# A change to a kernel

A Trainium2 kernel in raw Bass. Each change is traced through the code before it is run; then its result is given, and at the end why.

## The inputs

From the reference program:

~~~python
kernel_name = 'mk_vit_tower_d1_tok_img2048_r4_e84625'
_drawn_inputs = setup_inputs
def setup_inputs(seed: int=0):
    np.random.seed(seed)
    _w = jnp.asarray
    def _rec_inputs():
        import jax
        import jax.numpy as jnp
        _rk = jax.random.key(seed)
        x = -0.00178296 + 0.498989 * jax.random.normal(jax.random.fold_in(_rk, 1), (32, 256, 64, 2), jnp.float32)
        return x
    x = _rec_inputs()
    def _L0_tok_setup():
        import jax, jax.numpy as jnp
        import numpy as np
        H, N, CCH, LLEN = (256, 64, 1, 512)
        key = jax.random.key(seed)
        k1, k2 = jax.random.split(key, 2)
        log_dt = jax.random.uniform(k1, (H,), jnp.float32, float(np.log(0.001)), float(np.log(0.1)))
        C = 0.5 * jax.random.normal(k2, (CCH, H, N, 2), jnp.float32)
        log_w_real = jnp.full((H, N), float(np.log(0.5)), jnp.float32)
        w_imag = jnp.broadcast_to(np.pi * jnp.arange(N, dtype=jnp.float32), (H, N)) + jnp.zeros((H, N), jnp.float32)
        return {'C': C, 'log_dt': log_dt, 'log_w_real': log_w_real, 'w_imag': w_imag, 'L': LLEN}
    _L0_tok_all = _L0_tok_setup()
    _L0_tok_in = {k: v for k, v in _L0_tok_all.items() if k in ('log_dt', 'log_w_real', 'w_imag')}
    del _L0_tok_all
    def _L0_attn_setup():
        import jax, jax.numpy as jnp
        import numpy as np
        key = jax.random.key(seed)
        B, C, N = (8, 64, 512)
        x = jax.random.normal(key, (B, C, N), dtype=jnp.float32)
        return {'x': x}
    _L0_attn_all = _L0_attn_setup()
    _L0_attn_in = {k: v for k, v in _L0_attn_all.items() if k in ()}
    del _L0_attn_all
    def _L0_ffn_setup():
        import jax, jax.numpy as jnp
        import numpy as np
        B, S, D, E, FF, TOPK = (4, 512, 512, 8, 128, 2)
        key = jax.random.key(seed)
        k0, k1, k2, k3, k4 = jax.random.split(key, 5)
        x = jax.random.normal(k0, (B, S, D), dtype=jnp.float32)
        router_w = jax.random.normal(k1, (E, D), dtype=jnp.float32) * 0.02
        w1 = jax.random.normal(k2, (E, D, FF), dtype=jnp.float32) * 0.02
        w2 = jax.random.normal(k3, (E, FF, D), dtype=jnp.float32) * 0.02
        w3 = jax.random.normal(k4, (E, D, FF), dtype=jnp.float32) * 0.02
        return {'x': x, 'router_w': router_w, 'w1': w1, 'w2': w2, 'w3': w3}
    _L0_ffn_all = _L0_ffn_setup()
    _L0_ffn_in = {k: v for k, v in _L0_ffn_all.items() if k in ('router_w', 'w1', 'w2', 'w3')}
    del _L0_ffn_all
    return {'x': x, 'L0_tok_log_dt': _L0_tok_in['log_dt'], 'L0_tok_log_w_real': _L0_tok_in['log_w_real'], 'L0_tok_w_imag': _L0_tok_in['w_imag'], 'L0_ffn_router_w': _L0_ffn_in['router_w'], 'L0_ffn_w1': _L0_ffn_in['w1'], 'L0_ffn_w2': _L0_ffn_in['w2'], 'L0_ffn_w3': _L0_ffn_in['w3']}
def setup_inputs(seed=0):
    import zlib
    import numpy as np
    out = dict(_drawn_inputs(seed))
    spreads = {'L0_tok_log_w_real': (-0.6931471824645996, 0.2)}
    factors = {'L0_ffn_router_w': 3.686, 'L0_ffn_w1': 3.312, 'L0_ffn_w2': 3.242, 'L0_ffn_w3': 3.251}
    for name, (base, spread) in spreads.items():
        noise = np.random.default_rng([zlib.crc32(name.encode()), seed]).standard_normal(out[name].shape)
        drawn = base * np.exp(spread * noise) if base else spread * noise
        out[name] = jnp.asarray(drawn.astype(out[name].dtype))
    for name, factor in factors.items():
        out[name] = (out[name] * factor).astype(out[name].dtype)
    return out
~~~

## The kernel

This version passes the check below. Parts that the changes do not touch are left out, as marked.

~~~python
import math
import concourse.bass as bass
from concourse import mybir
from contextlib import ExitStack
F32 = mybir.dt.float32
BF16 = mybir.dt.bfloat16
F16 = mybir.dt.float16
I32 = mybir.dt.int32
U32 = mybir.dt.uint32
ALU = mybir.AluOpType
ACT = mybir.ActivationFunctionType
AX_X = mybir.AxisListType.X
P = 128
FINE = 128
FINE_LO = 16
EPS = 1e-5
DMA = 16
TURN = 6.2831850
HALF_TURN = 3.1415925
ROUND = 12582912.0
LOG2E = 1.0 / math.log(2.0)
TWO_PI = 2.0 * math.pi
LN2_PARTS = (0.693359375, math.log(2.0) - 0.693359375)
TWO_PI_PARTS = (6.28125, 1.9340515136718750e-3, TWO_PI - 6.28125 - 1.9340515136718750e-3)
TAYLOR = [1.0 / math.factorial(k) for k in range(7, 0, -1)]
HALVINGS = 6
EXPM1_LOW = -32.0
GROUP = 8
class Chain:
    def __init__(self, engine, semaphore, start=0):
        self.engine, self.semaphore, self.start, self.count = engine, semaphore, start, 0
    def step(self, instruction, held=None):
        self.count += 1
        instruction.then_inc(self.semaphore, 1)
        self.engine.wait_ge(self.semaphore, self.start + self.count)
        if held is not None:
            self.engine.sem_inc(held, 1)
def transpose(nc, out, in_, ident, start=True, stop=True):
    return nc.tensor.matmul(out, in_, ident, is_transpose=True, start=start, stop=stop, skip_group_check=True)
def build_tables(nc, D, T, sem):
    H = D["log_dt"].shape[0]
    N = D["w_imag"].shape[0]
    M = T["coarse_a"].shape[1] + 1
    POWERS = [a0 for a0 in range(FINE_LO)] + [FINE_LO * a1 for a1 in range(FINE // FINE_LO)] \
        + [FINE * m for m in range(1, M)]
    HI0 = FINE_LO
    CO0 = HI0 + FINE // FINE_LO
    ALL = len(POWERS)
    inputs_here = sem("inputs_here")
    consts_set = sem("consts_set")
    pool_chain = sem("pool_chain")
    v_chain = sem("v_chain")
    re_ready = sem("re_ready")
    angle_ready = sem("angle_ready")
    decay_ready = sem("decay_ready")
    lo_turns = sem("lo_turns")
    hi_turns = sem("hi_turns")
    sines_ready = sem("sines_ready")
    waves_ready = sem("waves_ready")
    abs_ready = sem("abs_ready")
    hi_scaled = sem("hi_scaled")
    with nc.Block() as block:
        @block.sync
        def _(sp):
            sp.dma_start(T["logs"][:, 0:H],
                         D["log_dt"].rearrange("(a h) -> a h", a=1).to_broadcast([P, H])).then_inc(inputs_here, DMA)
            for half in range(2):
                rows = slice(half * N, (half + 1) * N)
                sp.dma_start(T["w_imag"][rows, :], D["w_imag"][:, :]).then_inc(inputs_here, DMA)
                sp.dma_start(T["decay"][rows, :], D["log_w_real"][:, :]).then_inc(inputs_here, DMA)
            sp.dma_start(T["router_t"][:], D["router_t"].rearrange("(k p) e -> p k e", p=P)).then_inc(inputs_here, DMA)
        @block.gpsimd
        def _(pool):
            G = nc.gpsimd
            chain = Chain(pool, pool_chain)
            chain.step(G.memset(T["ident"][:], 0.0))
            chain.step(G.affine_select(out=T["ident"][:], in_=T["ident"][:], compare_op=ALU.not_equal, fill=1.0,
                                       base=0, pattern=[[-1, P]], channel_multiplier=1))
            chain.step(G.iota(T["ids_int"][:], pattern=[[1, T["expert_ids"].shape[1]]], base=0, channel_multiplier=0))
            G.tensor_copy(T["ident_b"][:], T["ident"][:]).then_inc(consts_set, 1)
            G.tensor_copy(T["ident16"][:], T["ident"][:]).then_inc(consts_set, 1)
            pool.wait_ge(inputs_here, 6 * DMA)
            rest = T["router_t"][:]
            for part in range(3):
                now = T["router_parts"][:, :, part, :]
                chain.step(G.tensor_copy(now, rest))
                if part < 2:
                    chain.step(G.tensor_tensor(rest, rest, now, ALU.subtract))
            G.tensor_copy(T["expert_ids"][:], T["ids_int"][:]).then_inc(consts_set, 1)
            G.memset(T["minus_half"][:], -0.5).then_inc(consts_set, 1)
            G.memset(T["quarter"][:], 0.5 * HALF_TURN).then_inc(consts_set, 1)
            pool.wait_ge(waves_ready, 1)
            hi = slice(HI0, CO0)
            G.tensor_tensor(T["cosine"][:, hi, :], T["cosine"][:, hi, :], T["size"][:, hi, :], ALU.mult)
            G.tensor_tensor(T["frac"][:, hi, :], T["frac"][:, hi, :], T["size"][:, hi, :], ALU.mult).then_inc(hi_scaled, 1)
            co = slice(CO0, ALL)
            G.tensor_tensor(T["coarse_a"][:], T["cosine"][:, co, :], T["size"][:, co, :], ALU.mult)
            G.tensor_tensor(T["coarse_b"][:], T["frac"][:, co, :], T["size"][:, co, :], ALU.mult).then_inc(consts_set, 1)
            pool.wait_ge(consts_set, 6)
            G.tensor_scalar(T["coarse_b"][0:N, :, :], T["coarse_b"][0:N, :, :], -1.0, None, ALU.mult)
            pool.wait_ge(waves_ready, 2)
            G.tensor_tensor(T["lo_cos"][:], T["cosine"][:, 0:FINE_LO, :], T["size"][:, 0:FINE_LO, :], ALU.mult)\
                .then_inc(consts_set, 1)
        @block.vector
        def _(dve):
            V = nc.vector
            step = Chain(dve, v_chain).step
            def horner(q, r):
                step(V.tensor_scalar(q, r, TAYLOR[0], None, ALU.mult))
                for c in TAYLOR[1:]:
                    step(V.scalar_tensor_tensor(out=q, in0=q, scalar=c, in1=r, op0=ALU.add, op1=ALU.mult))
            dve.wait_ge(inputs_here, 6 * DMA)
            x, k, r, dt, ki = (T[n][:] for n in ("logs", "k", "r", "dt", "ki"))
            step(V.tensor_scalar(k, x, LOG2E, ROUND, ALU.mult, ALU.add))
            step(V.tensor_scalar(k, k, ROUND, -126.0, ALU.subtract, ALU.max))
            step(V.tensor_scalar(k, k, 127.0, None, ALU.min))
            step(V.scalar_tensor_tensor(out=r, in0=k, scalar=-LN2_PARTS[0], in1=x, op0=ALU.mult, op1=ALU.add))
            step(V.scalar_tensor_tensor(out=r, in0=k, scalar=-LN2_PARTS[1], in1=r, op0=ALU.mult, op1=ALU.add))
# ... lines 119 to 121 left out
            step(V.scalar_tensor_tensor(out=dt, in0=dt, scalar=1.0, in1=ki.bitcast(F32), op0=ALU.add, op1=ALU.mult))
            re, im, wi, decay, rad, turns = (T[n][:] for n in ("re", "im", "w_imag", "decay", "rad", "turns"))
            step(V.tensor_tensor(im, wi, dt, ALU.mult))
            step(V.tensor_scalar(k, im, 1.0 / TWO_PI, ROUND, ALU.mult, ALU.add))
# ... lines 126 to 141 left out
                    last = V.scalar_tensor_tensor(out=T["frac"][:, i, :], in0=turns, scalar=float(POWERS[i]),
                                                  in1=T["whole"][:, i, :], op0=ALU.mult, op1=ALU.subtract)
# ... lines 144 to 161 left out
            step(V.tensor_tensor(t, er, decay, ALU.mult))
            step(V.tensor_tensor(gr, gr, t, ALU.subtract))
            step(V.tensor_tensor(gi, ei, decay, ALU.mult))
            step(V.tensor_tensor(t, er, wi, ALU.mult))
            step(V.tensor_tensor(gi, gi, t, ALU.add))
            lo, hi = slice(0, N), slice(N, P)
            vr, vi = T["vr"], T["vi"]
            step(V.scalar_tensor_tensor(out=vr[lo, :], in0=gr[lo, :], scalar=2.0, in1=d[lo, :], op0=ALU.mult, op1=ALU.mult))
            step(V.scalar_tensor_tensor(out=vi[lo, :], in0=gi[lo, :], scalar=-2.0, in1=d[lo, :], op0=ALU.mult, op1=ALU.mult))
            step(V.scalar_tensor_tensor(out=vr[hi, :], in0=gi[hi, :], scalar=2.0, in1=d[hi, :], op0=ALU.mult, op1=ALU.mult))
            step(V.scalar_tensor_tensor(out=vi[hi, :], in0=gr[hi, :], scalar=2.0, in1=d[hi, :], op0=ALU.mult, op1=ALU.mult))
            dve.wait_ge(waves_ready, 2)
            step(V.tensor_tensor(T["lo_sin"][:], T["frac"][:, 0:HI0, :], T["size"][:, 0:HI0, :], ALU.mult))
            dve.wait_ge(hi_scaled, 1)
            a, b, u = T["hi_a"][:], T["hi_b"][:], T["size"][:, HI0:CO0, :]
            co, si = T["cosine"][:, HI0:CO0, :], T["frac"][:, HI0:CO0, :]
            vrb = vr[:].unsqueeze(1).to_broadcast([P, CO0 - HI0, H])
            vib = vi[:].unsqueeze(1).to_broadcast([P, CO0 - HI0, H])
            step(V.tensor_tensor(a, co, vrb, ALU.mult))
            step(V.tensor_tensor(u, si, vib, ALU.mult))
            step(V.tensor_tensor(a, a, u, ALU.subtract))
            step(V.tensor_tensor(b, co, vib, ALU.mult))
            step(V.tensor_tensor(u, si, vrb, ALU.mult))
            step(V.scalar_tensor_tensor(out=b, in0=b, scalar=-1.0, in1=u, op0=ALU.mult, op1=ALU.subtract))
        @block.scalar
        def _(act):
            S = nc.scalar
            act.wait_ge(inputs_here, 6 * DMA)
            S.activation(T["decay"][:], T["decay"][:], ACT.Exp).then_inc(decay_ready, 1)
            act.wait_ge(re_ready, 1)
            for i in range(ALL):
                S.activation(T["size"][:, i, :], T["re"][:], ACT.Exp, scale=float(POWERS[i]))
            act.wait_ge(angle_ready, 1)
            S.activation(T["s"][:], T["rad"][:], ACT.Sin)
            S.activation(T["sh"][:], T["rad"][:], ACT.Sin, scale=0.5).then_inc(sines_ready, 1)
            act.wait_ge(consts_set, 5)
            for n, (turns, part) in enumerate(((hi_turns, slice(HI0, ALL)), (lo_turns, slice(0, HI0)))):
                act.wait_ge(turns, 1)
                S.activation(T["cosine"][:, part, :], T["frac"][:, part, :], ACT.Abs).then_inc(abs_ready, 1)
                act.wait_ge(abs_ready, n + 1)
                S.activation(T["frac"][:, part, :], T["frac"][:, part, :], ACT.Sin, scale=TURN)
                S.activation(T["cosine"][:, part, :], T["cosine"][:, part, :], ACT.Sin, scale=-TURN,
                             bias=T["quarter"][:, 0:1]).then_inc(waves_ready, 1)
def mix_tokens(nc, D, T, W, PS, sem):
    H = D["log_dt"].shape[0]
    N = D["w_imag"].shape[0]
    M = T["coarse_a"].shape[1] + 1
    B = D["c"].shape[3]
    GROUPS = H // GROUP
    HALF = GROUP // 2
    A1 = FINE // FINE_LO
    c_here = [sem(f"c_here{p}") for p in range(2)]
    c_copied = sem("c_copied")
    q_part_ready = sem("q_part_ready")
    p_part_ready = sem("p_part_ready")
    q_first = sem("q_first")
    p_first = sem("p_first")
    q_ready = sem("q_ready")
# ... lines 220 to 222 left out
    def c_count(g, p):
        return (g - p) * 2 * DMA + 4 * DMA
    def fine(table, q):
        return T[table][:, :, bass.ds(q * HALF, HALF)].rearrange("p a h -> p h a")
    def low(table, q):
        return fine(table, q).unsqueeze(2).to_broadcast([P, HALF, A1, FINE_LO])
    def high(table, q):
        return fine(table, q).unsqueeze(3).to_broadcast([P, HALF, A1, FINE_LO])
    def coarse(table, g):
        return T[table][:, :, bass.ds(g * GROUP, GROUP)].unsqueeze(3).to_broadcast([P, M - 1, GROUP, B])
    def over_steps(c):
        return c.unsqueeze(1).to_broadcast([P, M - 1, GROUP, B])
    with nc.Block() as block:
        @block.sync
        def _(sp):
            def load(g, p):
                for half in range(2):
                    rows = slice(half * N, (half + 1) * N)
                    for exchanged in range(2):
                        sp.dma_start(W["c"][p][rows, exchanged, :, :], D["c"][half ^ exchanged, :, bass.ds(g * GROUP, GROUP), :]).then_inc(c_here[p], DMA)
            load(0, 0)
            load(1, 1)
            with sp.Fori(1, GROUPS // 2) as i:
                for p in range(2):
                    for readers in (p_first, p_part_ready, c_copied):
                        sp.wait_ge(readers, 2 * i + p - 1)
                    load(2 * i + p, p)
        @block.gpsimd
        def _(pool):
            G = nc.gpsimd
            def p_part(g, p, first):
                pool.wait_ge(c_here[p], c_count(g, p))
                if not first:
                    pool.wait_ge(p_ready, g)
                G.tensor_tensor(W["p_part"][:], coarse("coarse_b", g), over_steps(W["c"][p][:, 1, :, :]), ALU.mult)\
                    .then_inc(p_part_ready, 1)
            def q_parts(g, first):
                for s in range(2):
                    q = 2 * g + s
                    if not first:
                        pool.wait_ge(q_ready, q - 1)
                    G.tensor_tensor(W["q_part"][s][:], high("hi_b", q), low("lo_sin", q), ALU.mult)\
                        .then_inc(q_part_ready, 1)
            p_part(0, 0, True)
            q_parts(0, True)
            with pool.Fori(0, GROUPS // 2 - 1) as i:
                for p in range(2):
                    p_part(2 * i + p + 1, 1 - p, False)
                    q_parts(2 * i + p + 1, False)
            p_part(GROUPS - 1, 1, False)
            q_parts(GROUPS - 1, False)
        @block.scalar
        def _(act):
            S = nc.scalar
            def copy_c(g, p, first):
                act.wait_ge(c_here[p], c_count(g, p))
                if not first:
                    act.wait_ge(products_ready, 2 * (g - 1))
                S.activation(W["p"][p][:, 0, :, :], W["c"][p][:, 0, :, :], ACT.Copy).then_inc(c_copied, 1)
            def store(g, p):
                for s in range(2):
                    q = 2 * g + s
                    act.wait_ge(products_ready, q + 1)
                    S.activation(T["h_t"][:, :, :, bass.ds(q * HALF, HALF)].rearrange("a b m h -> a h m b"),
                                 PS[2 * p + s][:].rearrange("a (h m b) -> a h m b", h=HALF, m=M), ACT.Copy)\
                        .then_inc(products_stored, 1)
            copy_c(0, 0, True)
            copy_c(1, 1, True)
            with act.Fori(0, GROUPS // 2 - 1) as i:
                for p in range(2):
                    store(2 * i + p, p)
                    copy_c(2 * i + p + 2, p, False)
            store(GROUPS - 2, 0)
            store(GROUPS - 1, 1)
        @block.vector
        def _(dve):
            V = nc.vector
            def group(g, p, first):
                def q_start(s):
                    q = 2 * g + s
                    if not first or p:
                        dve.wait_ge(products_ready, q - 1)
                    V.tensor_tensor(W["q"][s][:], high("hi_a", q), low("lo_cos", q), ALU.mult).then_inc(q_first, 1)
                def q_end(s):
                    q = 2 * g + s
                    dve.wait_ge(q_part_ready, q + 1)
                    dve.wait_ge(q_first, q + 1)
                    V.tensor_tensor(W["q"][s][:], W["q"][s][:], W["q_part"][s][:], ALU.add).then_inc(q_ready, 1)
                dve.wait_ge(c_here[p], c_count(g, p))
                V.tensor_tensor(W["p"][p][:, 1:M, :, :], coarse("coarse_a", g), over_steps(W["c"][p][:, 0, :, :]), ALU.mult)\
                    .then_inc(p_first, 1)
                q_start(0)
                dve.wait_ge(p_part_ready, g + 1)
                dve.wait_ge(p_first, g + 1)
                V.tensor_tensor(W["p"][p][:, 1:M, :, :], W["p"][p][:, 1:M, :, :], W["p_part"][:], ALU.add)\
                    .then_inc(p_ready, 1)
                q_end(0)
                q_start(1)
                q_end(1)
            group(0, 0, True)
            group(1, 1, True)
            with dve.Fori(1, GROUPS // 2) as i:
                for p in range(2):
                    group(2 * i + p, p, False)
        @block.tensor
        def _(pe):
            def group(g, p, first):
                pe.wait_ge(c_copied, g + 1)
                pe.wait_ge(p_ready, g + 1)
                for s in range(2):
                    q = 2 * g + s
                    pe.wait_ge(q_ready, q + 1)
                    if not first:
                        pe.wait_ge(products_stored, q - 3)
                    for h in range(HALF):
                        last = nc.tensor.matmul(PS[2 * p + s][:, h * P:(h + 1) * P],
                                                W["q"][s][:, h, :, :].rearrange("p a1 a0 -> p (a1 a0)"),
                                                W["p"][p][:, :, s * HALF + h, :], start=True, stop=True)
                    last.then_inc(products_ready, 1)
            group(0, 0, True)
            group(1, 1, True)
            with pe.Fori(1, GROUPS // 2) as i:
                for p in range(2):
                    group(2 * i + p, p, False)
def tower(nc, D, T, W, PS, sem, out):
    B = D["c"].shape[3]
    E = D["w1"].shape[0]
    L = D["w1"].shape[1]
    M = L // FINE
    HC = D["log_dt"].shape[0] // P
    LC = L // P
    HALF = E // 2
    A, F, G_BANK, O_BANK = PS[0:2], PS[2:6], PS[6], PS[7]
    turned16 = PS[6][:].bitcast(F16)
    turned_b = PS[6][:].bitcast(BF16)
    weights_here = sem("weights_here")
# ... lines 359 to 400 left out
    def row(b, c):
        return W["rows"][:, bass.ds(b, 1), c, :].rearrange("p o l -> p (o l)")
    def norms(b, n, c):
        if n == 0:
            return c + 1 if isinstance(b, int) and b == 0 else 2 * HC * b - HC + c + 1
        return 2 * HC * b + (HC if isinstance(b, int) and b == B - 1 else 2 * HC) + c + 1
    def run(engine, step):
        def at(t):
            have = lambda b: b if 0 <= b < B else None
            step(have(t), have(t - 1), have(t - 2), have(t + 1))
        for t in range(-1, 3):
            at(t)
        with engine.Fori(3, B - 1) as t:
            step(t, t - 1, t - 2, t + 1)
        for t in range(B - 1, B + 2):
            at(t)
    with nc.Block() as block:
        @block.sync
        def _(sp):
            def step(t, u, v, a):
                if a is not None:
                    sp.wait_ge(x_turned, HC * a)
                    sp.dma_start(W["h"][:], T["h_t"][:, bass.ds(a, 1), :, :].rearrange("a o m h -> a (o m) h"))\
                        .then_inc(h_here, DMA)
                for b, c in ((v, 1), (u, 0)):
                    if b is not None:
                        sp.wait_ge(result_ready, HC * b + c + 1)
                        sp.dma_start(out[bass.ds(b, 1), c * P:(c + 1) * P, :].rearrange("o p l -> (o p) l"),
                                     row(b, c)).then_inc(stored, DMA)
            run(sp, step)
            sp.wait_ge(stored, DMA * HC * B)
        @block.gpsimd
        def _(pool):
            G = nc.gpsimd
            for e in range(E):
                for w, name in enumerate(("w1", "w3")):
                    pool.dma_start(W["up"][:, :, e // HALF, w, (e % HALF) * P:(e % HALF + 1) * P],
                                   D[name][e, :, :].rearrange("(k p) f -> p k f", p=P)).then_inc(weights_here, DMA)
            pool.dma_start(W["down"][:], D["w2"].rearrange("e f d -> f e d")).then_inc(weights_here, DMA)
            def step(t, u, v, a):
                def norm(b, n, c):
                    count = norms(b, n, c)
                    scale = W["scale"][:, n, c:c + 1]
                    pool.wait_ge(moments_ready, count)
                    pool.sem_inc(pool_held, 1)
                    G.tensor_scalar(scale, W["moments"][:, n, c, 1:2], EPS, None, ALU.add).then_inc(scale_ready, 1)
                    pool.wait_ge(scale_ready, 2 * count - 1)
                    G.tensor_tensor(scale, scale, T["minus_half"][:], ALU.pow).then_inc(scale_ready, 1)
                    pool.wait_ge(scale_ready, 2 * count)
                    pool.sem_inc(pool_held, 1)
                    G.tensor_scalar(W["shift"][:, n, c:c + 1], W["moments"][:, n, c, 0:1], -1.0, scale,
                                    ALU.mult, ALU.mult).then_inc(norm_ready, 1)
                if a is not None:
                    for c in range(HC):
                        norm(a, 0, c)
                    for c in range(HC):
                        pool.wait_ge(x_hi_ready, HC * a + c + 1)
                        G.tensor_tensor(W["x_lo"][:, c, :], W["whole"][:, c, :], W["x_hi"][:, c, :], ALU.subtract)\
                            .then_inc(x_lo_ready, 1)
                if t is not None:
                    for c in range(HC):
                        norm(t, 1, c)
                    for c in range(HC):
                        pool.wait_ge(y_hi_ready, HC * t + c + 1)
                        G.tensor_tensor(W["y_lo"][:, c, :], W["whole"][:, c, :], W["y_hi"][:, c, :], ALU.subtract)\
                            .then_inc(y_lo_ready, 1)
            run(pool, step)
        @block.tensor
        def _(pe):
            mm = nc.tensor.matmul
            ident, ident16, ident_b = T["ident"][:], T["ident16"][:], T["ident_b"][:]
            def step(t, u, v, a):
# ... lines 473 to 487 left out
                def turn_probs(i):
                    pe.wait_ge(probs_ready, LC * t + i + 1)
                    if 1 <= i <= 2:
                        pe.wait_ge(p_lo_ready, LC * t + i)
                    for j in range(LC):
                        last = transpose(nc, A[i // 3][:, j * P:(j + 1) * P], W["probs"][:, i, j * P:(j + 1) * P],
                                         ident, start=(j == 0), stop=(j == LC - 1))
                    last.then_inc(probs_turned, 1)
                def turn_h(c):
                    if c == 0:
                        pe.wait_ge(h_here, DMA * (a + 1))
                    if t is not None:
                        pe.wait_ge(p_lo_ready, LC * t + c + 3)
                    for m in range(M):
                        last = transpose(nc, A[c][:, m * P:(m + 1) * P], W["h"][:, m, c * P:(c + 1) * P], ident,
                                         start=(m == 0), stop=(m == M - 1))
                    last.then_inc(x_turned, 1)
                def context(c):
                    if c == 0:
                        pe.wait_ge(p_lo_ready, LC * t + LC)
                    if a is not None:
                        pe.wait_ge(x_hi_ready, HC * a + c + 1)
                    for j in range(LC):
                        hi, lo = W["xt_hi"][:, c, j, :], W["xt_lo"][:, c, j, :]
                        mm(A[c][:], hi, W["p_hi"][:, j, :], start=(j == 0), stop=False)
                        mm(A[c][:], hi, W["p_lo"][:, j, :], start=False, stop=False)
                        last = mm(A[c][:], lo, W["p_hi"][:, j, :], start=False, stop=(j == LC - 1))
                    last.then_inc(context_ready, 1)
                def turn_x(part, n, ready, turned):
                    pe.wait_ge(ready, HC * a + HC)
                    if t is not None:
                        pe.wait_ge(h2_ready, HC * t + n + 1)
                    bank = A[n][:].bitcast(F16)
                    for c in range(HC):
                        for j in range(LC):
                            at = (c * LC + j) * P
                            last = transpose(nc, bank[:, at:at + P], W[part][:, c, j * P:(j + 1) * P], ident16)
                    last.then_inc(turned, 1)
# ... lines 526 to 537 left out
                def router(c):
                    pe.wait_ge((yt_dve, yt_act)[c], u + 1)
                    if c == 0 and not (isinstance(u, int) and u == 0):
                        pe.wait_ge(result_ready, HC * u - 1)
                    width = 3 * E
                    for n in range(2):
                        for k in range(LC):
                            last = mm(O_BANK[:, c * width:(c + 1) * width], W["yt"][:, c, n, k, :],
                                      T["router_parts"][:, k, :, :].rearrange("p s e -> p (s e)"),
                                      start=(n == 0 and k == 0), stop=(n == 1 and k == LC - 1))
                    if c == HC - 1:
                        last.then_inc(router_ready, 1)
                def up(c, half):
                    if isinstance(u, int) and u == 0:
                        pe.wait_ge(weights_here, DMA * (2 * E + 1))
                        if c == 1:
                            pe.wait_ge(hidden_ready, half + 1)
                    else:
                        pe.wait_ge(hidden_ready, 4 * u + 2 * c + half - 1)
                    for w in range(2):
                        for k in range(LC):
# ... lines 559 to 561 left out
                def turn_hidden(b, c, next_y):
                    pe.wait_ge(hidden_ready, 4 * b + 2 * c + 2)
                    if not (isinstance(b, int) and b == 0 and c == 0):
                        pe.wait_ge(hidden_t_ready, HC * b + c)
                    if next_y is not None:
                        pe.wait_ge(yt_act, next_y + 1)
                    for e in range(E):
                        last = transpose(nc, turned_b[:, e * P:(e + 1) * P], W["hidden"][:, c, e, :], ident_b)
                    last.then_inc(hidden_turned, 1)
                def down(b, c, next_router):
                    pe.wait_ge(hidden_t_ready, HC * b + c + 1)
                    if not (isinstance(b, int) and b == 0 and c == 0):
                        pe.wait_ge(result_ready, HC * b + c)
                    if next_router is not None:
                        pe.wait_ge(router_read, next_router + 1)
                    for e in range(E):
                        last = mm(O_BANK[:], W["hidden_t"][:, c, e, :], W["down"][:, e, :], start=(e == 0), stop=(e == E - 1))
                    last.then_inc(down_ready, 1)
# ... lines 580 to 627 left out
        def _(act):
            S = nc.scalar
            def step(t, u, v, a):
                def exp(i):
                    act.wait_ge(max_ready, LC * t + i + 1)
                    S.activation(W["probs"][:, i, :], A[min(i, 1)][:], ACT.Exp, bias=W["neg_max"][:, i:i + 1],
                                 accum_out=W["row_sum"][:, i:i + 1]).then_inc(exp_ready, 1)
                def copy_yt():
                    act.wait_ge(y_turned, HC * u + 2)
                    S.activation(W["yt"][:, 1, :, :, :], turned16.rearrange("l (n k t) -> l n k t", n=2, k=LC), ACT.Copy)\
                        .then_inc(yt_act, 1)
                def probs_hi(i):
                    act.wait_ge(probs_turned, LC * t + i + 1)
                    S.activation(W["p_hi"][:, :, i * P:(i + 1) * P],
                                 A[i // 3][:].rearrange("j (k i) -> j k i", k=LC), ACT.Copy).then_inc(p_hi_ready, 1)
                def silu(c, half):
                    act.wait_ge(up_ready, 4 * u + 2 * c + half + 1)
                    S.activation(W["silu"][:, half, :], F[2 * half][:], ACT.Silu).then_inc(silu_ready, 1)
                def keep_h(c):
                    act.wait_ge(moments_ready, norms(a, 0, c))
                    S.activation(row(a, c), A[c][:], ACT.Copy)
                def normalise(n, b, c, source, hi, ready):
                    act.wait_ge(norm_ready, norms(b, n, c))
                    for to in ("whole", hi):
                        last = S.activation(W[to][:, c, :], source, ACT.Identity, bias=W["shift"][:, n, c:c + 1],
                                            scale=W["scale"][:, n, c:c + 1])
                    last.then_inc(ready, 1)
# ... lines 655 to 662 left out
                if u is not None:
                    act.wait_ge(gap_ready, u + 1)
                    S.activation(W["gap_exp"][:], W["gap"][:], ACT.Exp).then_inc(gap_exp_ready, 1)
                if t is not None:
# ... lines 667 to 688 left out
                if a is not None:
                    act.wait_ge(x_lo_turned, a + 1)
                    S.activation(W["xt_lo"][:], A[1][:].bitcast(F16).rearrange("j (c k n) -> j c k n", c=HC, k=LC),
                                 ACT.Copy).then_inc(xt_lo_ready, 1)
                if t is not None:
                    normalise(1, t, 1, row(t, 1), "y_hi", y_hi_ready)
            run(act, step)
        @block.vector
        def _(dve):
            V = nc.vector
            GATE_STEPS = 8
            def step(t, u, v, a):
                def moments(n, b, c, source):
                    V.bn_stats(W["stats"][:, c, :], source).then_inc(stats_ready, 1)
                    dve.wait_ge(stats_ready, norms(b, n, c))
                    dve.sem_inc(dve_held, 1)
                    V.bn_aggr(W["moments"][:, n, c, :], W["stats"][:, c, :]).then_inc(moments_ready, 1)
                def row_max(i):
                    dve.wait_ge(scores_ready, LC * t + i + 1)
                    V.tensor_reduce(W["neg_max"][:, i:i + 1], A[min(i, 1)][:], AX_X, ALU.max, negate=True)\
                        .then_inc(max_ready, 1)
                def divide(i):
                    dve.wait_ge(exp_ready, LC * t + i + 1)
                    V.reciprocal(W["row_inv"][:, i:i + 1], W["row_sum"][:, i:i + 1]).then_inc(att_chain, 1)
                    dve.wait_ge(att_chain, LC * t + i + 1)
                    V.tensor_scalar(W["probs"][:, i, :], W["probs"][:, i, :], W["row_inv"][:, i:i + 1], None, ALU.mult)\
                        .then_inc(probs_ready, 1)
                def probs_lo(i):
                    dve.wait_ge(p_hi_ready, LC * t + i + 1)
                    cols = slice(i * P, (i + 1) * P)
                    V.tensor_tensor(W["p_lo"][:, :, cols], A[i // 3][:].rearrange("j (k i) -> j k i", k=LC),
                                    W["p_hi"][:, :, cols], ALU.subtract).then_inc(p_lo_ready, 1)
                def copy_yt():
                    dve.wait_ge(y_turned, HC * u + 1)
                    V.tensor_copy(W["yt"][:, 0, :, :, :], turned16.rearrange("l (n k t) -> l n k t", n=2, k=LC))\
                        .then_inc(yt_dve, 1)
                def top_two():
# ... lines 726 to 731 left out
                    gates.step(V.max(W["top"][:, 1, :], W["logits"][:, 1, :]))
                    V.tensor_tensor(W["gap"][:], W["top"][:, :, 1], W["top"][:, :, 0], ALU.subtract).then_inc(gap_ready, 1)
                    V.max_index(W["index"][:, 0, :], W["top"][:, 0, :], W["logits"][:, 0, :])
                    gates.step(V.max_index(W["index"][:, 1, :], W["top"][:, 1, :], W["logits"][:, 1, :]))
                    gates.step(V.tensor_copy(W["index_f"][:], W["index"][:, :, 0:2]))
                def gate():
# ... lines 738 to 746 left out
                    gates.step(V.tensor_tensor(W["gates"][:], W["picked"][:, 0, :, :], W["picked"][:, 1, :, :], ALU.add))
                def hidden(c, half):
                    dve.wait_ge(silu_ready, 4 * u + 2 * c + half + 1)
                    for e in range(HALF):
                        last = V.scalar_tensor_tensor(
                            out=W["hidden"][:, c, half * HALF + e, :], in0=F[2 * half + 1][:, e * P:(e + 1) * P],
                            scalar=W["gates"][:, c, half * HALF + e:half * HALF + e + 1],
                            in1=W["silu"][:, half, e * P:(e + 1) * P], op0=ALU.mult, op1=ALU.mult)
                    last.then_inc(hidden_ready, 1)
                def copy_hidden(b, c):
                    dve.wait_ge(hidden_turned, HC * b + c + 1)
                    V.tensor_copy(W["hidden_t"][:, c, :, :], turned_b.rearrange("f (e n) -> f e n", e=E))\
                        .then_inc(hidden_t_ready, 1)
                def add_context(c):
                    dve.wait_ge(context_ready, HC * t + c + 1)
                    V.tensor_tensor(row(t, c), A[c][:], row(t, c), ALU.add).then_inc(h2_ready, 1)
                    dve.wait_ge(h2_ready, HC * t + c + 1)
                    dve.sem_inc(dve_held, 1)
                    moments(1, t, c, row(t, c))
                def result(b, c):
                    dve.wait_ge(down_ready, HC * b + c + 1)
                    V.tensor_tensor(row(b, c), O_BANK[:], row(b, c), ALU.add).then_inc(result_ready, 1)
# ... lines 769 to 822 left out
def build(nc, D, out):
    B, H, L = out.shape
    N = D["w_imag"].shape[0]
    E, LD, FF = D["w1"].shape
    M = L // FINE
    HC, LC = H // P, L // P
    assert 2 * N == P and FF == P and LD == L and M * B == P
    with ExitStack() as ctx:
        def sem(name):
            return ctx.enter_context(nc.semaphore(name))
        def tiles(stack, shapes):
            return {n: stack.enter_context(nc.sbuf_tensor(n, shape, dt)) for n, (shape, dt) in shapes.items()}
        T = tiles(ctx, {
# ... lines 836 to 840 left out
        PS = [ctx.enter_context(nc.psum_tensor(f"bank{i}", [P, 512], F32)) for i in range(8)]
        with ExitStack() as token_stack:
            HI = FINE // FINE_LO
            T.update(tiles(token_stack, {
                "lo_cos": ([P, FINE_LO, H], F32), "lo_sin": ([P, FINE_LO, H], F32),
                "hi_a": ([P, HI, H], F32), "hi_b": ([P, HI, H], F32),
                "coarse_a": ([P, M - 1, H], F32), "coarse_b": ([P, M - 1, H], F32), "quarter": ([P, 1], F32),
            }))
            flat = T["h_t"][:].rearrange("a b m h -> a (b m h)")
            at = 0
            S = dict(T)
            for n in ("logs", "k", "r", "dt", "ki", "w_imag", "decay", "re", "im", "rad", "turns", "y", "e", "s", "sh",
                      "er", "ei", "d", "t", "gr", "gi", "vr", "vi"):
                S[n] = flat[:, at:at + H]
                at += H
            powers = FINE_LO + HI + M - 1
            for n in ("whole", "frac", "size"):
                S[n] = flat[:, at:at + powers * H].rearrange("p (a h) -> p a h", a=powers)
                at += powers * H
            S["cosine"] = S["whole"]
            S["ki"] = S["ki"].bitcast(I32)
            S["ids_int"] = flat[:, at:at + E].bitcast(I32)
            build_tables(nc, D, S, sem)
            with ExitStack() as work_stack:
                W = {n: [work_stack.enter_context(nc.sbuf_tensor(f"{n}_{p}", shape, F32)) for p in range(2)]
                     for n, shape in (("q", [P, GROUP // 2, HI, FINE_LO]), ("q_part", [P, GROUP // 2, HI, FINE_LO]),
                                      ("p", [P, M, GROUP, B]), ("c", [P, 2, GROUP, B]))}
                W["p_part"] = work_stack.enter_context(nc.sbuf_tensor("p_part", [P, M - 1, GROUP, B], F32))
                mix_tokens(nc, D, T, W, PS, sem)
        with ExitStack() as tower_stack:
            W = tiles(tower_stack, {
                "up": ([P, LC, 2, 2, E // 2 * FF], BF16), "down": ([P, E, L], BF16), "h": ([P, M, H], F32),
                "whole": ([P, HC, L], F32), "x_hi": ([P, HC, L], F16), "x_lo": ([P, HC, L], F16),
                "xt_hi": ([P, HC, LC, P], F16), "xt_lo": ([P, HC, LC, P], F16),
                "probs": ([P, LC, L], F32), "p_hi": ([P, LC, L], F16), "p_lo": ([P, LC, L], F16),
                "y_hi": ([P, HC, L], F16), "y_lo": ([P, HC, L], F16),
                "yt": ([P, HC, 2, LC, P], F16), "silu": ([P, 2, 512], F32),
                "hidden": ([P, HC, E, FF], BF16), "hidden_t": ([P, HC, E, P], BF16),
                "stats": ([P, HC, 6], F32), "moments": ([P, 2, HC, 2], F32), "scale": ([P, 2, HC], F32),
                "shift": ([P, 2, HC], F32), "neg_max": ([P, LC], F32), "row_sum": ([P, LC], F32),
                "row_inv": ([P, LC], F32), "logits": ([P, HC, E], F32), "top": ([P, HC, 8], F32),
# ... lines 882 to 887 left out
_OUT = (32, 256, 512)
def kernel(**inputs):
# ... lines 890 to 904 left out
    D = {n: nc.dram_tensor(f"in_{n}", a.shape, _mybir.dt.from_np(a.dtype), kind="ExternalInput").ap()
         for n, a in laid.items()}
    out = nc.dram_tensor("out_0", _OUT, _mybir.dt.float32, kind="ExternalOutput").ap()
# ... lines 908 to 911 left out
~~~

## The check

Each version is built for the chip and then run in the instruction-level simulator with its race detector on. The run must end, and the outputs must be finite and agree with the reference within bounds. A version can fail by a data race, a semaphore race, a deadlock, NaN or inf, wrong values, a read of memory that it has not written, or a refusal by the build. The simulator fills memory that was never written with NaN and refuses most reads of bytes that still belong to an earlier tile.

## Change 1, to the kernel above

~~~diff
--- before.py
+++ after.py
@@ -37,7 +37,13 @@
             self.engine.sem_inc(held, 1)
 def transpose(nc, out, in_, ident, start=True, stop=True):
     return nc.tensor.matmul(out, in_, ident, is_transpose=True, start=start, stop=stop, skip_group_check=True)
-def build_tables(nc, D, T, sem):
+def load_c(sp, D, T, g, p, c_here):
+    N = D["w_imag"].shape[0]
+    for half in range(2):
+        for exchanged in range(2):
+            sp.dma_start(T["c"][p][half * N:(half + 1) * N, exchanged, :, :],
+                         D["c"][half ^ exchanged, :, bass.ds(g * GROUP, GROUP), :]).then_inc(c_here[p], DMA)
+def build_tables(nc, D, T, sem, c_here):
     H = D["log_dt"].shape[0]
     N = D["w_imag"].shape[0]
     M = T["coarse_a"].shape[1] + 1
@@ -46,6 +52,7 @@
     HI0 = FINE_LO
     CO0 = HI0 + FINE // FINE_LO
     ALL = len(POWERS)
+    LO_HALF = FINE_LO // 2
     inputs_here = sem("inputs_here")
     consts_set = sem("consts_set")
     pool_chain = sem("pool_chain")
@@ -58,6 +65,8 @@
     sines_ready = sem("sines_ready")
     waves_ready = sem("waves_ready")
     abs_ready = sem("abs_ready")
+    v_known = sem("v_known")
+    sin_v_ready = sem("sin_v_ready")
     hi_scaled = sem("hi_scaled")
     with nc.Block() as block:
         @block.sync
@@ -69,6 +78,8 @@
                 sp.dma_start(T["w_imag"][rows, :], D["w_imag"][:, :]).then_inc(inputs_here, DMA)
                 sp.dma_start(T["decay"][rows, :], D["log_w_real"][:, :]).then_inc(inputs_here, DMA)
             sp.dma_start(T["router_t"][:], D["router_t"].rearrange("(k p) e -> p k e", p=P)).then_inc(inputs_here, DMA)
+            for g in range(2):
+                load_c(sp, D, T, g, g, c_here)
         @block.gpsimd
         def _(pool):
             G = nc.gpsimd
@@ -95,12 +106,13 @@
             G.tensor_tensor(T["frac"][:, hi, :], T["frac"][:, hi, :], T["size"][:, hi, :], ALU.mult).then_inc(hi_scaled, 1)
             co = slice(CO0, ALL)
             G.tensor_tensor(T["coarse_a"][:], T["cosine"][:, co, :], T["size"][:, co, :], ALU.mult)
-            G.tensor_tensor(T["coarse_b"][:], T["frac"][:, co, :], T["size"][:, co, :], ALU.mult).then_inc(consts_set, 1)
-            pool.wait_ge(consts_set, 6)
-            G.tensor_scalar(T["coarse_b"][0:N, :, :], T["coarse_b"][0:N, :, :], -1.0, None, ALU.mult)
+            G.tensor_tensor(T["coarse_b"][:], T["frac"][:, co, :], T["size"][:, co, :], ALU.mult)
+            pool.wait_ge(v_known, 1)
+            for to, v in (("sin_vi", "vi"), ("sin_vr", "vr")):
+                G.tensor_tensor(T[to], T["frac"][:, hi, :], T[v][:].unsqueeze(1).to_broadcast([P, CO0 - HI0, H]), ALU.mult)\
+                    .then_inc(sin_v_ready, 1)
             pool.wait_ge(waves_ready, 2)
-            G.tensor_tensor(T["lo_cos"][:], T["cosine"][:, 0:FINE_LO, :], T["size"][:, 0:FINE_LO, :], ALU.mult)\
-                .then_inc(consts_set, 1)
+            G.tensor_tensor(T["lo_cos"][:, 0:LO_HALF, :], T["cosine"][:, 0:LO_HALF, :], T["size"][:, 0:LO_HALF, :], ALU.mult)
         @block.vector
         def _(dve):
             V = nc.vector
@@ -109,6 +121,8 @@
                 step(V.tensor_scalar(q, r, TAYLOR[0], None, ALU.mult))
                 for c in TAYLOR[1:]:
                     step(V.scalar_tensor_tensor(out=q, in0=q, scalar=c, in1=r, op0=ALU.add, op1=ALU.mult))
+            V.memset(T["signed_turn"][0:N, :], -TURN).then_inc(consts_set, 1)
+            V.memset(T["signed_turn"][N:P, :], TURN).then_inc(consts_set, 1)
             dve.wait_ge(inputs_here, 6 * DMA)
             x, k, r, dt, ki = (T[n][:] for n in ("logs", "k", "r", "dt", "ki"))
             step(V.tensor_scalar(k, x, LOG2E, ROUND, ALU.mult, ALU.add))
@@ -170,19 +184,20 @@
             step(V.scalar_tensor_tensor(out=vi[lo, :], in0=gi[lo, :], scalar=-2.0, in1=d[lo, :], op0=ALU.mult, op1=ALU.mult))
             step(V.scalar_tensor_tensor(out=vr[hi, :], in0=gi[hi, :], scalar=2.0, in1=d[hi, :], op0=ALU.mult, op1=ALU.mult))
             step(V.scalar_tensor_tensor(out=vi[hi, :], in0=gr[hi, :], scalar=2.0, in1=d[hi, :], op0=ALU.mult, op1=ALU.mult))
+            V.sem_inc(v_known, 1)
             dve.wait_ge(waves_ready, 2)
             step(V.tensor_tensor(T["lo_sin"][:], T["frac"][:, 0:HI0, :], T["size"][:, 0:HI0, :], ALU.mult))
             dve.wait_ge(hi_scaled, 1)
-            a, b, u = T["hi_a"][:], T["hi_b"][:], T["size"][:, HI0:CO0, :]
-            co, si = T["cosine"][:, HI0:CO0, :], T["frac"][:, HI0:CO0, :]
-            vrb = vr[:].unsqueeze(1).to_broadcast([P, CO0 - HI0, H])
-            vib = vi[:].unsqueeze(1).to_broadcast([P, CO0 - HI0, H])
-            step(V.tensor_tensor(a, co, vrb, ALU.mult))
-            step(V.tensor_tensor(u, si, vib, ALU.mult))
-            step(V.tensor_tensor(a, a, u, ALU.subtract))
-            step(V.tensor_tensor(b, co, vib, ALU.mult))
-            step(V.tensor_tensor(u, si, vrb, ALU.mult))
-            step(V.scalar_tensor_tensor(out=b, in0=b, scalar=-1.0, in1=u, op0=ALU.mult, op1=ALU.subtract))
+            co = T["cosine"][:, HI0:CO0, :]
+            for to, v in (("hi_a", vr), ("hi_b", vi)):
+                step(V.tensor_tensor(T[to][:], co, v[:].unsqueeze(1).to_broadcast([P, CO0 - HI0, H]), ALU.mult))
+            dve.wait_ge(sin_v_ready, 1)
+            V.tensor_tensor(T["hi_a"][:], T["hi_a"][:], T["sin_vi"], ALU.subtract)
+            dve.wait_ge(sin_v_ready, 2)
+            V.scalar_tensor_tensor(out=T["hi_b"][:], in0=T["hi_b"][:], scalar=-1.0, in1=T["sin_vr"],
+                                   op0=ALU.mult, op1=ALU.subtract)
+            V.tensor_tensor(T["lo_cos"][:, LO_HALF:, :], T["cosine"][:, LO_HALF:FINE_LO, :],
+                            T["size"][:, LO_HALF:FINE_LO, :], ALU.mult)
         @block.scalar
         def _(act):
             S = nc.scalar
@@ -194,15 +209,18 @@
             act.wait_ge(angle_ready, 1)
             S.activation(T["s"][:], T["rad"][:], ACT.Sin)
             S.activation(T["sh"][:], T["rad"][:], ACT.Sin, scale=0.5).then_inc(sines_ready, 1)
-            act.wait_ge(consts_set, 5)
+            act.wait_ge(consts_set, 7)
             for n, (turns, part) in enumerate(((hi_turns, slice(HI0, ALL)), (lo_turns, slice(0, HI0)))):
                 act.wait_ge(turns, 1)
                 S.activation(T["cosine"][:, part, :], T["frac"][:, part, :], ACT.Abs).then_inc(abs_ready, 1)
                 act.wait_ge(abs_ready, n + 1)
-                S.activation(T["frac"][:, part, :], T["frac"][:, part, :], ACT.Sin, scale=TURN)
+                S.activation(T["frac"][:, part.start:min(part.stop, CO0), :], T["frac"][:, part.start:min(part.stop, CO0), :], ACT.Sin, scale=TURN)
+                if n == 0:
+                    S.activation(T["frac"][:, CO0:ALL, :], T["frac"][:, CO0:ALL, :], ACT.Sin,
+                                 scale=T["signed_turn"][:, 0:1])
                 S.activation(T["cosine"][:, part, :], T["cosine"][:, part, :], ACT.Sin, scale=-TURN,
                              bias=T["quarter"][:, 0:1]).then_inc(waves_ready, 1)
-def mix_tokens(nc, D, T, W, PS, sem):
+def mix_tokens(nc, D, T, W, PS, sem, c_here):
     H = D["log_dt"].shape[0]
     N = D["w_imag"].shape[0]
     M = T["coarse_a"].shape[1] + 1
@@ -210,7 +228,6 @@
     GROUPS = H // GROUP
     HALF = GROUP // 2
     A1 = FINE // FINE_LO
-    c_here = [sem(f"c_here{p}") for p in range(2)]
     c_copied = sem("c_copied")
     q_part_ready = sem("q_part_ready")
     p_part_ready = sem("p_part_ready")
@@ -235,18 +252,11 @@
     with nc.Block() as block:
         @block.sync
         def _(sp):
-            def load(g, p):
-                for half in range(2):
-                    rows = slice(half * N, (half + 1) * N)
-                    for exchanged in range(2):
-                        sp.dma_start(W["c"][p][rows, exchanged, :, :], D["c"][half ^ exchanged, :, bass.ds(g * GROUP, GROUP), :]).then_inc(c_here[p], DMA)
-            load(0, 0)
-            load(1, 1)
             with sp.Fori(1, GROUPS // 2) as i:
                 for p in range(2):
                     for readers in (p_first, p_part_ready, c_copied):
                         sp.wait_ge(readers, 2 * i + p - 1)
-                    load(2 * i + p, p)
+                    load_c(sp, D, T, 2 * i + p, p, c_here)
         @block.gpsimd
         def _(pool):
             G = nc.gpsimd
@@ -254,7 +264,7 @@
                 pool.wait_ge(c_here[p], c_count(g, p))
                 if not first:
                     pool.wait_ge(p_ready, g)
-                G.tensor_tensor(W["p_part"][:], coarse("coarse_b", g), over_steps(W["c"][p][:, 1, :, :]), ALU.mult)\
+                G.tensor_tensor(W["p_part"][:], coarse("coarse_b", g), over_steps(T["c"][p][:, 1, :, :]), ALU.mult)\
                     .then_inc(p_part_ready, 1)
             def q_parts(g, first):
                 for s in range(2):
@@ -278,7 +288,7 @@
                 act.wait_ge(c_here[p], c_count(g, p))
                 if not first:
                     act.wait_ge(products_ready, 2 * (g - 1))
-                S.activation(W["p"][p][:, 0, :, :], W["c"][p][:, 0, :, :], ACT.Copy).then_inc(c_copied, 1)
+                S.activation(W["p"][p][:, 0, :, :], T["c"][p][:, 0, :, :], ACT.Copy).then_inc(c_copied, 1)
             def store(g, p):
                 for s in range(2):
                     q = 2 * g + s
@@ -309,7 +319,7 @@
                     dve.wait_ge(q_first, q + 1)
                     V.tensor_tensor(W["q"][s][:], W["q"][s][:], W["q_part"][s][:], ALU.add).then_inc(q_ready, 1)
                 dve.wait_ge(c_here[p], c_count(g, p))
-                V.tensor_tensor(W["p"][p][:, 1:M, :, :], coarse("coarse_a", g), over_steps(W["c"][p][:, 0, :, :]), ALU.mult)\
+                V.tensor_tensor(W["p"][p][:, 1:M, :, :], coarse("coarse_a", g), over_steps(T["c"][p][:, 0, :, :]), ALU.mult)\
                     .then_inc(p_first, 1)
                 q_start(0)
                 dve.wait_ge(p_part_ready, g + 1)
@@ -432,11 +442,13 @@
         @block.gpsimd
         def _(pool):
             G = nc.gpsimd
-            for e in range(E):
-                for w, name in enumerate(("w1", "w3")):
-                    pool.dma_start(W["up"][:, :, e // HALF, w, (e % HALF) * P:(e % HALF + 1) * P],
-                                   D[name][e, :, :].rearrange("(k p) f -> p k f", p=P)).then_inc(weights_here, DMA)
-            pool.dma_start(W["down"][:], D["w2"].rearrange("e f d -> f e d")).then_inc(weights_here, DMA)
+            def load_weights():
+                for half in range(2):
+                    for w, name in enumerate(("w1", "w3")):
+                        for e in range(half * HALF, (half + 1) * HALF):
+                            pool.dma_start(W["up"][:, :, half, w, (e % HALF) * P:(e % HALF + 1) * P],
+                                           D[name][e, :, :].rearrange("(k p) f -> p k f", p=P)).then_inc(weights_here, DMA)
+                pool.dma_start(W["down"][:], D["w2"].rearrange("e f d -> f e d")).then_inc(weights_here, DMA)
             def step(t, u, v, a):
                 def norm(b, n, c):
                     count = norms(b, n, c)
@@ -457,6 +469,8 @@
                         pool.wait_ge(x_hi_ready, HC * a + c + 1)
                         G.tensor_tensor(W["x_lo"][:, c, :], W["whole"][:, c, :], W["x_hi"][:, c, :], ALU.subtract)\
                             .then_inc(x_lo_ready, 1)
+                    if isinstance(a, int) and a == 0:
+                        load_weights()
                 if t is not None:
                     for c in range(HC):
                         norm(t, 1, c)
@@ -845,7 +859,10 @@
                 "lo_cos": ([P, FINE_LO, H], F32), "lo_sin": ([P, FINE_LO, H], F32),
                 "hi_a": ([P, HI, H], F32), "hi_b": ([P, HI, H], F32),
                 "coarse_a": ([P, M - 1, H], F32), "coarse_b": ([P, M - 1, H], F32), "quarter": ([P, 1], F32),
+                "signed_turn": ([P, 1], F32),
             }))
+            T["c"] = [token_stack.enter_context(nc.sbuf_tensor(f"c_{p}", [P, 2, GROUP, B], F32)) for p in range(2)]
+            c_here = [sem(f"c_here{p}") for p in range(2)]
             flat = T["h_t"][:].rearrange("a b m h -> a (b m h)")
             at = 0
             S = dict(T)
@@ -857,16 +874,19 @@
             for n in ("whole", "frac", "size"):
                 S[n] = flat[:, at:at + powers * H].rearrange("p (a h) -> p a h", a=powers)
                 at += powers * H
+            for n in ("sin_vi", "sin_vr"):
+                S[n] = flat[:, at:at + HI * H].rearrange("p (a h) -> p a h", a=HI)
+                at += HI * H
             S["cosine"] = S["whole"]
             S["ki"] = S["ki"].bitcast(I32)
             S["ids_int"] = flat[:, at:at + E].bitcast(I32)
-            build_tables(nc, D, S, sem)
+            build_tables(nc, D, S, sem, c_here)
             with ExitStack() as work_stack:
                 W = {n: [work_stack.enter_context(nc.sbuf_tensor(f"{n}_{p}", shape, F32)) for p in range(2)]
                      for n, shape in (("q", [P, GROUP // 2, HI, FINE_LO]), ("q_part", [P, GROUP // 2, HI, FINE_LO]),
-                                      ("p", [P, M, GROUP, B]), ("c", [P, 2, GROUP, B]))}
+                                      ("p", [P, M, GROUP, B]))}
                 W["p_part"] = work_stack.enter_context(nc.sbuf_tensor("p_part", [P, M - 1, GROUP, B], F32))
-                mix_tokens(nc, D, T, W, PS, sem)
+                mix_tokens(nc, D, T, W, PS, sem, c_here)
         with ExitStack() as tower_stack:
             W = tiles(tower_stack, {
                 "up": ([P, LC, 2, 2, E // 2 * FF], BF16), "down": ([P, E, L], BF16), "h": ([P, M, H], F32),
~~~

### Trace

1. Hunks in order.
 - `load_c` is a new helper that writes `T["c"][p]` and increments `c_here[p]`.
 - `build_tables` gains `c_here`, `LO_HALF` = 8, and the semaphores `v_known` and `sin_v_ready`. SP loads groups 0 and 1 of `c` in the tables block.
 - Pool: the in-place negation of `coarse_b` and its wait go. Products `sin_vi` and `sin_vr` arrive, and `lo_cos` is halved.
 - DVE: two memsets of `signed_turn`, `v_known`, a new hi_a/hi_b ending, and the other half of `lo_cos`.
 - ACT: the wait on `consts_set` becomes 7, and the sine is split with a per-partition scale.
 - `mix_tokens` reads `T["c"]`.
 - Tower: `load_weights` is moved and reordered.
 - `build`: new tiles and views.

2. Sizes. H = 256, N = 64, L = 512, M = 4, B = 32, E = 8. `POWERS` has 16 + 8 + 3 = 27 entries, HI0 = 16, CO0 = 24, ALL = 27.

3. `c` loads. Each `load_c` issues 2 x 2 DMAs of 16, so 64 per group. `c_count(0,0)` = 64, `c_count(1,1)` = 64, `c_count(2,0)` = 2*32 + 64 = 128, and the last, `c_count(31,1)`, = 30*32 + 64 = 1024 = 16 loads x 64. The first load of each parity now comes from the earlier block and the loop from i = 1 supplies the other 15. All readers use `T["c"]`, and `T["c"]` is set before `S = dict(T)`, so both names reach one buffer. The reload waits `2*i + p - 1` on the three readers stand unchanged. No count is lost.

4. Does the early `c` write hit live bytes? `T["c"]` is its own pair of tensors in `token_stack`, not a slice of `flat`. It is disjoint from the tables.

5. `flat` room. 23 names x 256 = 5888. Three tables of 27*256 = 6912 bring it to 26624. Two of 8*256 = 2048 bring it to 30720. `ids_int` takes 8 more, 30728. `h_t` has 32*4*256 = 32768 per partition. The new views fit, and each has its own columns.

6. SBUF bytes per partition in the token phase: `h_t` 131072; `lo_*` 32768; `hi_*` 16384; `coarse_*` 6144; `quarter` and `signed_turn` 8; `c` 4096; q 4096; q_part 4096; p 8192; p_part 3072. The sum is 209928, against about 212992 usable. The long-lived tiles are in left-out lines of `build`. From their uses, ident 512, two 16-bit copies 512, router_t 128 and router_parts 192 leave over a KiB. `c` merely changes stack, so growth is one [P,1] tile. Space is not the fault.

7. `consts_set`. Pool adds five: `ident_b`, `ident16`, `expert_ids`, `minus_half`, `quarter`. DVE adds two. ACT's `wait_ge(consts_set, 7)` needs all seven, so no subset can meet it. The removed wait for 6 went with its increment, and the increment on `lo_cos` had no waiter among the printed lines.

8. Sign of `coarse_b`. Before, rows 0:64 were multiplied by -1. Now those rows have `signed_turn` = -TURN, and sin(-x) = -sin(x). At n = 0 the slices are 16:24 and 24:27; at n = 1, `min(16, 24)` gives 0:16. All 27 are covered once. Per-partition scale is an allowed ACTIVATE operand, and its memsets are behind the wait for 7. The values agree.

9. hi_a and hi_b. The old a = co*vr - si*vi; the new one is `hi_a` = co*vr, then minus `sin_vi` = si*vi. The old b = -(co*vi) - si*vr; the new one matches with `sin_vr`. DVE's products are both stepped through `v_chain` before being read again, and `sin_v_ready` 1 and 2 arrive in Pool's order. The algebra holds.

10. `v_known`. `V.sem_inc(v_known, 1)` is a sequencer increment, which does not signal completion by itself. Just before it, however, `step(... out=vi[hi, :] ...)` makes the queue wait on `v_chain`, so vr and vi have landed. Pool's read of `vr` and `vi` is ordered.

11. Pool's other operand in those products: `T["frac"][:, hi, :]`. Who wrote it last? Pool itself: `G.tensor_tensor(T["frac"][:, hi, :], T["frac"][:, hi, :], T["size"][:, hi, :], ALU.mult).then_inc(hi_scaled, 1)`. Between this write and the new read stand two multiplies, for `coarse_a` and `coarse_b`, and `pool.wait_ge(v_known, 1)`. Pool never waits on `hi_scaled`.

12. Could `v_known` carry that order? DVE raises it before `dve.wait_ge(waves_ready, 2)` and before `dve.wait_ge(hi_scaled, 1)`. The printed DVE code ahead of it waits on nothing that follows Pool's scaling, and the only printed increment of `hi_scaled` is the one on that write. So `v_known` can be 1 long before Pool scales `frac`, and the wait passes at once.

13. Does Pool's queue order suffice? The Trainium skill's GPSIMD page says consecutive Pool instructions are no barrier: completion gates what waits on the instruction's semaphore and does not hold back the next instruction. Its measured stale read concerns partitions of a different core. Here both instructions use the same partitions on each core, and two instructions lie between, so silicon may give right data. For a checker that orders accesses by semaphores, the write and read stay unordered. The kernel guards its own read-after-write everywhere printed: `chain.step` on `ident` and `router_parts`, `pool.wait_ge(scale_ready, 2 * count)`, and `dve.wait_ge(p_first, g + 1)` even with `q_start(0)` between. The block that was removed also had one, `pool.wait_ge(consts_set, 6)`. The new read has none.

14. Deadlock? Pool raises `hi_scaled` before waiting on `v_known`; DVE raises `v_known` before waiting on `hi_scaled`. ACT needs neither. No cycle among the printed lines; 144 to 161 are left out.

15. `lo_cos`. Pool writes 0:8 and DVE 8:16, disjoint bytes, both after `waves_ready` 2. Later readers are in the next block. The earlier code relied on the block's end there too: no engine waited on the old `lo_cos` increment, and DVE read it in `mix_tokens`. The final unsignalled writes depend on that same end-of-block synchronisation.

16. `load_weights`. At t = -1, a is the int 0, so it runs exactly once, after `x_lo`. It issues 2*2*4 + 1 = 17 DMAs, and `up` waits `DMA * (2 * E + 1)` = 272 at u = 0, which is step t = 1. Destinations match the old `e // HALF`, `e % HALF` mapping. That closes.

17. Weighing. Counts, values, space and the moved loads come out sound. The one open place is Pool's read of the scaled `frac` for `sin_vi` and `sin_vr`, ordered after its own write by queue position alone. The values would probably be right if it were tolerated, so the likely failure is a data race on `frac[:, 16:24, :]`. The doubt is whether program order on Pool with two instructions between is accepted. The forecast is a data race reported in the tables block.

Verdict before the run: it fails with a data race (chance of passing: 33 in 100).

### Result

The version failed with a data race.

~~~text
RaceCondition: Single-core race (core 0)
READ(h_t) without proper synchronization with prior op WRITE(h_t) which is Pool instruction #20, but this READ is only synchronized with Pool instructions through #18.
Prior Instruction I-94 :  PL TensorTensor out=[dt.float32@h_t_set+16896:[[32768, 128], [1, 2048]]] in=[dt.float32@h_t_set+16896:[[32768, 128], [1, 2048]], dt.float32@h_t_set+23808:[[32768, 128], [1, 2048]]] op=AluOpType.mult  update:S[hi_scaled]++1
Current Instruction I-98 :  PL TensorTensor wait:S[v_known]>=1 out=[dt.float32@h_t_set+26624:[[32768, 128], [1, 2048]]] in=[dt.float32@h_t_set+16896:[[32768, 128], [1, 2048]], dt.float32@h_t_set+5632:[[32768, 128], [0, 8], [1, 256]]] op=AluOpType.mult  update:S[sin_v_ready]++1
~~~

## Trying a fix

Steps 11 to 13 found this. I-94 is Pool's scaling of `frac[:, hi, :]` at `h_t` offset 16896, instruction #20, raising `hi_scaled`. I-98 reads that range for `sin_vi` behind only `v_known`, covering Pool through #18. Pool must wait for `hi_scaled` 1; one wait covers `sin_vr` too.

~~~diff
--- before.py
+++ after.py
@@ -108,4 +108,5 @@
             G.tensor_tensor(T["coarse_a"][:], T["cosine"][:, co, :], T["size"][:, co, :], ALU.mult)
             G.tensor_tensor(T["coarse_b"][:], T["frac"][:, co, :], T["size"][:, co, :], ALU.mult)
+            pool.wait_ge(hi_scaled, 1)
             pool.wait_ge(v_known, 1)
             for to, v in (("sin_vi", "vi"), ("sin_vr", "vr")):
~~~

The only printed increment of `hi_scaled` sits on the scaling of `frac`, ahead of the new wait in Pool's queue, so the wait can be met and both products follow the completed write. It adds no increment, space or cycle. What remains is a fault hidden so far: DVE now ends the tables block with unsignalled writes of `hi_a`, `hi_b` and `lo_cos`, which rely on the block's end, and some lines are left out. A pass is likely. Chance of passing: 88 in 100.

The patched version passed the check.

The run confirms that the read now follows the completed scaling; the patched version was not run on a chip. The wait cures the ordering and keeps the change; it gives up only the freedom of Pool's cores to start `sin_vi` before the scaling is complete on all of them. The printed lines do not show that `v_known` is what covers Pool through #18, as the try says: that cover likely comes from `waves_ready`, since ACT first waits for `consts_set` 7. The printed lines show no second gap of this kind.

## Why change 1 failed

The rule that decides the case is the checker's: an earlier place in Pool's queue does not order a read after a write; the completion semaphore does. Before the change DVE formed both products, behind `dve.wait_ge(hi_scaled, 1)`.

Harm on a chip is unclear. Both operands start at partition 0, so each core rereads what it wrote itself, with two multiplies between, whereas the GPSIMD page's measured stale read is of another core's partitions.

The trace in hindsight. The forecast was right, and steps 11 to 13 decided it. Recounted, 5888, 26624, 209928 bytes, 272 and 1024 hold. Step 17's doubt, whether queue order with two instructions between is accepted, is settled for the checker: it is not. The patched version adds one wait and passes, so the sign, count, space, `lo_cos` and weight-load steps raised no further fault in the simulator, though no run tested those hunks alone. Steps 12 and 14 rested partly on left-out DVE lines, and step 6 on left-out tile shapes.

To carry over. When work moves to the engine that produced its input, check that the engine waits on the completion semaphore of its own producer or of a later compute instruction of that engine, or has an explicit drain between; a wait on another engine's increment serves as well only if that increment is itself ordered after the producer's completion, directly or through further waits.
